# A change to a kernel

A Trainium2 kernel in Tile. Each change is traced through the code before it is run; then its result is given, and at the end why.

## The inputs

From the reference program:

~~~python
kernel_name = 'mk_gnn_resnorm_d4_gnn_r8_887f20'
~~~

The reference program's inputs, by name, type and shape:

~~~text
x: float32 [1250, 1024]
src: int32 [21250]
dst: int32 [21250]
L0_gnn_qmask: float32 [50, 60, 2]
L0_gnn_W1: float32 [1024, 512]
L0_gnn_b1: float32 [512]
L0_gnn_gate_w: float32 [4, 1024, 1]
L0_gnn_gate_b: float32 [4, 1]
L1_gnn_W_self0: float32 [1024, 1024]
L1_gnn_W_neigh0: float32 [1024, 1024]
L1_gnn_b0: float32 [1024]
L1_gnn_W_self1: float32 [1024, 1024]
L1_gnn_W_neigh1: float32 [1024, 1024]
L1_gnn_b1: float32 [1024]
L2_gnn_W: float32 [1024, 1024]
L2_gnn_a: float32 [1, 2048]
L3_gnn_W: float32 [1024, 1024]
L3_gnn_b: float32 [1024]
~~~

## The kernel

This version passes the check below. Parts that the changes do not touch are left out, as marked.

~~~python
import math
from contextlib import ExitStack
import concourse.bass as bass
import concourse.tile as tile
from concourse import mybir
F32 = mybir.dt.float32
F16 = mybir.dt.float16
BF16 = mybir.dt.bfloat16
I32 = mybir.dt.int32
U8 = mybir.dt.uint8
AF = mybir.ActivationFunctionType
OP = mybir.AluOpType
AX = mybir.AxisListType
PSUM = bass.MemoryType.PSUM
DRAM = bass.MemoryType.DRAM
P = 128
N = 1250
D = 1024
H = 512
E = 21250
EB = 125
NB = 170
NT = 10
KD = 8
NK = 4
SZ = [min(P, N - P * i) for i in range(NT)]
OFF = [P * i for i in range(NT)]
CH = [(0, 384, 0, 3), (384, 384, 3, 6), (768, 482, 6, 10)]
FW = 209
SUB = 64
GA = (0, 260)
GB = (260, 520)
HALF = [(0, 5, 0, 640), (5, 10, 640, 610)]
EG = [(0, 4, 0, 512, 2), (4, 8, 512, 512, 2), (8, 10, 1024, 226, 4)]
HC = [(0, 342), (342, 342), (684, 341)]
EPS = 1e-5
BG0, BG1, BG2, BG3, BG4, BG5, BG6 = 20, 3, 3, 1, 8, 1000, 1
class Scales:
    def __init__(self, split):
        p = (lambda e: 2.0 ** e) if split else (lambda e: 1.0)
        self.x = p(8)
        self.w = p(10)
        self.g = p(8)
        self.m = p(8)
        self.n = p(10)
        self.h = p(7)
        self.y = p(7)
        self.h2 = p(8)
        self.e = p(9)
        self.z = p(7)
class Net:
    def __init__(self, tc, a, split):
        self.tc, self.nc, self.a, self.split = tc, tc.nc, a, split
        self.s = Scales(split)
        self.parts = (0, 1) if split else (0,)
        self.nflag = 0
    def pair(self, pool, shape, tag, name):
        if self.split:
            return pool.tile([P, 2] + shape, F16, tag=tag, name=name)
        return pool.tile([P, 1] + shape, F32, tag=tag, name=name)
    def terms(self, lf, rf):
        if not self.split:
            return [(lf(0), rf(0))]
        return [(lf(0), rf(0)), (lf(0), rf(1)), (lf(1), rf(0))]
    def product(self, ps, terms, first=True, last=True):
        n = len(terms)
        for t, (l, r) in enumerate(terms):
            self.nc.tensor.matmul(ps, l, r, start=(first and t == 0), stop=(last and t == n - 1))
    def flag(self, sz):
        if not self.split:
            return None
        c = self.nflag
        self.nflag += 1
        assert c < self.FL.shape[1]
        return self.FL[:sz, c:c + 1]
    def cut(self, dst, src, scale, sz, watch=False, act_scale=None):
        nc = self.nc
        if not self.split:
            nc.vector.tensor_scalar(dst(0), src, scale, None, op0=OP.mult)
            return
        if isinstance(scale, float):
            nc.scalar.activation(dst(0), src, AF.Copy, scale=scale)
        else:
            nc.scalar.activation(dst(0), src, AF.Identity, scale=scale)
        nc.vector.scalar_tensor_tensor(dst(1), src, scale, dst(0), op0=OP.mult, op1=OP.subtract,
                                       accum_out=self.flag(sz) if watch else None)
    def setup(self, ctx):
        nc, tc = self.nc, self.tc
        self.cp = ctx.enter_context(tc.tile_pool(name="cp", bufs=1))
        self.pp = ctx.enter_context(tc.tile_pool(name="pp", bufs=6, space=PSUM))
        self.dp = ctx.enter_context(tc.tile_pool(name="dp", bufs=1, space=DRAM))
        cp = self.cp
        self.identf = cp.tile([P, P], F32, name="identf")
        jp = cp.tile([P, P], I32, name="jp")
        nc.gpsimd.iota(jp, pattern=[[1, P]], base=0, channel_multiplier=-1)
        nc.vector.tensor_scalar(self.identf, jp, 0.0, None, op0=OP.is_equal)
        self.ident = self.identf
        if self.split:
            self.ident = cp.tile([P, P], F16, name="ident")
            nc.vector.tensor_copy(self.ident, self.identf)
        self.epsc = cp.tile([P, 1], F32, name="epsc")
        nc.vector.memset(self.epsc, EPS)
        self.gb = cp.tile([P, NK], F32, name="gb")
        nc.sync.dma_start(self.gb, bass.AP(tensor=self.a["gate_b"].tensor, offset=0, ap=[[0, P], [1, NK]]))
        self.b0 = cp.tile([P, KD], F32, name="b0")
        nc.sync.dma_start(self.b0, self.a["b0"].rearrange("(m p) -> p m", p=P))
        if self.s.h != 1.0:
            nc.vector.tensor_scalar(self.b0, self.b0, self.s.h, None, op0=OP.mult)
        self.deg = cp.tile([P, NT], F32, name="deg")
        nc.vector.memset(self.deg, 1.0)
        self.al = cp.tile([P, NT], F32, name="al")
        self.ar = cp.tile([P, NT], F32, name="ar")
        nc.vector.memset(self.al, 0.0)
        nc.vector.memset(self.ar, 0.0)
        self.vars = cp.tile([P, 3, NT], F32, name="vars")
        nc.vector.memset(self.vars, 1.0)
        if self.split:
            self.FL = cp.tile([P, 128], F32, name="FL")
            nc.vector.memset(self.FL, 0.0)
        fc = F16 if self.split else F32
        self.Cd = self.dp.tile([N, N], fc, name="Cd")
        self.CTd = self.dp.tile([N, N], fc, name="CTd")
        self.RAd = self.dp.tile([N, H], F32, name="RAd")
        self.X1d = self.dp.tile([N, D], F32, name="X1d")
        self.X2d = self.dp.tile([N, D], F32, name="X2d")
        self.X3d = self.dp.tile([N, D], F32, name="X3d")
        self.ctp = ctx.enter_context(tc.tile_pool(name="ctp", bufs=1 if self.split else 2))
        self.rowp = ctx.enter_context(tc.tile_pool(name="rowp", bufs=2))
    def ps(self, name="ps"):
        return self.pp.tile([P, 512], F32, tag="ps", name=name)
    def tp(self, shape, dt, name="tp"):
        return self.pp.tile(shape, dt, tag="tp", name=name, bufs=2)
    def row(self, cols, name):
        nc = self.nc
        t = self.rowp.tile([P, N], F32, tag="row", name=name)
        for i0 in range(0, NT, 4):
            i1 = min(NT, i0 + 4)
            ps = self.tp([P, 512], F32, "prow")
            for i in range(i0, i1):
                nc.tensor.transpose(ps[:, (i - i0) * P:(i - i0) * P + SZ[i]],
                                    cols[i].to_broadcast([SZ[i], P]), self.identf[:SZ[i], :SZ[i]])
            e = min(N, i1 * P)
            nc.vector.tensor_copy(t[:, i0 * P:e], ps[:, :e - i0 * P])
        return t
    def load_b(self, name, n, tag="row"):
        t = self.rowp.tile([P, n], F32, tag=tag, name=name)
        ap = self.a[name]
        self.nc.sync.dma_start(t, bass.AP(tensor=ap.tensor, offset=ap.offset, ap=[[0, P], [1, n]]))
        return t
    def edges(self, bp):
        nc = self.nc
        ei = bp.tile([EB, 2, NB], I32, name="ei")
        nc.sync.dma_start(ei[:, 1], self.a["dst"])
        nc.sync.dma_start(ei[:, 0], self.a["src"])
        self.ef = bp.tile([EB, 2, NB], F32, name="ef")
        nc.vector.tensor_copy(self.ef, ei)
        w = FW + 1 if self.split else NT * P
        self.iota = bp.tile([P, w], F16, name="iota")
        nc.gpsimd.iota(self.iota, pattern=[[1, w]], base=0, channel_multiplier=0,
                       allow_small_or_imprecise_dtypes=True)
    def counts_banded(self, bp):
        nc, tc = self.nc, self.tc
        self.edges(bp)
        src, dst = self.ef[:, 0], self.ef[:, 1]
        r = bp.tile([EB, NB], F32, name="er")
        v = bp.tile([EB, NB], F32, name="ev")
        g = bp.tile([EB, NB], F32, name="eg")
        nc.vector.tensor_copy(r, src)
        nc.vector.memset(v, 1.0)
        for f in range(1, 6):
            nc.vector.tensor_scalar(g, src, float(FW * f), None, op0=OP.is_ge)
            nc.vector.scalar_tensor_tensor(r, g, -float(FW), r, op0=OP.mult, op1=OP.add)
            nc.vector.scalar_tensor_tensor(v, g, 16.0 ** f - 16.0 ** (f - 1), v, op0=OP.mult, op1=OP.add)
        over = bp.tile([P, 1], F32, name="over")
        nc.vector.memset(over, -(2.0 ** 24 - 1) * 2.0 ** 20)
        self.degs = self.cp.tile([P, 2, NT], F32, name="degs")
        nc.vector.memset(self.degs, 0.5)
        bands = []
        for n0 in range(0, N, SUB):
            n1 = min(N, n0 + SUB)
            lo, hi = ((n * E / N, 4.75 * math.sqrt(2e4 * n / N * (1 - n / N))) for n in (n0, n1))
            bands.append((n0, n1, max(0, math.floor((lo[0] - lo[1]) / EB)),
                          min(NB, math.ceil((hi[0] + hi[1]) / EB))))
        width = max(hi - lo for _, _, lo, hi in bands)
        iota2 = bp.tile([EB, width, SUB], F16, name="iota2")
        nc.gpsimd.iota(iota2, pattern=[[0, width], [1, SUB]], base=0, channel_multiplier=0,
                       allow_small_or_imprecise_dtypes=True)
        self.CT = self.ctp.tile([P, NT, N], F16, tag="ct", name="CT")
        S, targets, rows = {}, {}, {}
        def prepare(u):
            if u >= len(bands):
                return
            n0, n1, lo, hi = bands[u]
            nb, w = hi - lo, n1 - n0
            dsh = bp.tile([EB, width], F32, tag="dsh", name="dsh", bufs=2)
            nc.vector.tensor_scalar(dsh[:, :nb], dst[:, lo:hi], -float(n0), None, op0=OP.add)
            drep = bp.tile([EB, width, SUB], F16, tag="drep", name="drep", bufs=2)
            nc.scalar.activation(drep[:, :nb], dsh[:, :nb, None].to_broadcast([EB, nb, SUB]), AF.Copy)
            t = bp.tile([EB, width, SUB], BF16, tag="W", name="W", bufs=3)
            nc.vector.tensor_tensor(t[:, :nb], drep[:, :nb], iota2[:, :nb], op=OP.is_equal)
            targets[u] = t
# ... lines 202 to 204 left out
        def build(i):
            sz = SZ[i]
            ps = self.ps("psC")
            for u in range(per * i, min(per * (i + 1), len(bands))):
# ... lines 209 to 211 left out
                for b in range(lo, hi):
                    if b not in S:
                        S[b] = bp.tile([EB, FW], BF16, tag="S", name="S", bufs=14)
                        nc.vector.tensor_scalar(S[b], self.iota[:EB, :FW], r[:, b:b + 1], v[:, b:b + 1],
                                                op0=OP.is_equal, op1=OP.mult)
                        yield
                    nc.tensor.matmul(ps[r0:r1, :FW], t[:, b - lo, :r1 - r0], S[b], start=(b == lo),
                                     stop=(b == hi - 1))
                prepare(u + per)
            v32 = bp.tile([P, FW], I32, name="v32", tag="v32", bufs=2)
            nib = bp.tile([P, 2, FW], I32, name="nib", tag="nib", bufs=2)
            c16 = bp.tile([P, 6 * FW], F16, name="c16", tag="c16", bufs=2)
            nc.scalar.activation(v32[:sz], ps[:sz, :FW], AF.Copy)
            nc.scalar.activation(nib[:sz, 0].bitcast(F32), ps[:sz, :FW], AF.Relu, bias=over[:sz], scale=2.0 ** 20,
                                 accum_out=self.flag(sz))
            nc.vector.tensor_scalar(nib[:sz, 0], v32[:sz], 0x0F0F0F, None, op0=OP.bitwise_and)
# ... lines 228 to 235 left out
        def turn(i):
            sz, c16 = SZ[i], rows.pop(i)
            for j0, j1 in ((0, 8), (8, 10)):
                t = self.tp([P, 8, P], F16, "tpC")
                for j in range(j0, j1):
                    nc.tensor.transpose(t[:SZ[j], j - j0, :sz], c16[:sz, OFF[j]:OFF[j] + SZ[j]],
                                        self.ident[:sz, :sz])
                full = [j for j in range(j0, j1) if SZ[j] == P]
                nc.scalar.activation(self.CT[:, full[0]:full[-1] + 1, OFF[i]:OFF[i] + sz],
                                     t[:, :len(full), :sz], AF.Copy)
                if j1 == NT:
                    nc.scalar.activation(self.CT[:SZ[9], 9, OFF[i]:OFF[i] + sz], t[:SZ[9], 9 - j0, :sz],
                                         AF.Copy)
        return build, turn
    def counts_general(self, bp):
        nc = self.nc
        self.edges(bp)
        src, dst = self.ef[:, 0], self.ef[:, 1]
        cs = [(0, 418), (418, 416), (834, 416)]
        for i in range(NT):
            ps = [self.ps(f"psC{c}") for c in range(3)]
            for b in range(NB):
                s = bp.tile([EB, N], BF16, tag="S", name="S", bufs=3)
                w = bp.tile([EB, P], BF16, tag="W", name="W", bufs=3)
                nc.vector.tensor_scalar(s, self.iota[:EB, :N], src[:, b:b + 1], None, op0=OP.is_equal)
                nc.vector.tensor_scalar(w[:, :SZ[i]], self.iota[:EB, OFF[i]:OFF[i] + SZ[i]], dst[:, b:b + 1],
                                        None, op0=OP.is_equal)
                for c, (o, n) in enumerate(cs):
                    nc.tensor.matmul(ps[c][:SZ[i], :n], w[:, :SZ[i]], s[:, o:o + n], start=(b == 0),
                                     stop=(b == NB - 1))
            cr = bp.tile([P, N], F32, tag="cr", name="cr", bufs=2)
            for c, (o, n) in enumerate(cs):
                nc.vector.tensor_copy(cr[:SZ[i], o:o + n], ps[c][:SZ[i], :n])
            nc.vector.reduce_sum(self.deg[:SZ[i], i:i + 1], cr[:SZ[i]], axis=AX.X)
            nc.sync.dma_start(self.Cd[OFF[i]:OFF[i] + SZ[i], :], cr[:SZ[i]])
            for j in range(NT):
                t = self.tp([P, P], F32, "tpC")
                nc.tensor.transpose(t[:SZ[j], :SZ[i]], cr[:SZ[i], OFF[j]:OFF[j] + SZ[j]],
                                    self.identf[:SZ[i], :SZ[i]])
                ct = bp.tile([P, P], F32, tag="ctt", name="ctt", bufs=3)
                nc.vector.tensor_copy(ct[:SZ[j], :SZ[i]], t[:SZ[j], :SZ[i]])
                nc.sync.dma_start(self.CTd[OFF[j]:OFF[j] + SZ[j], OFF[i]:OFF[i] + SZ[i]], ct[:SZ[j], :SZ[i]])
    def ct(self, j):
        if self.split:
            return self.CT[:SZ[j], j]
        t = self.ctp.tile([P, N], F32, tag="ct", name="ctj")
        self.nc.sync.dma_start(t[:SZ[j]], self.CTd[OFF[j]:OFF[j] + SZ[j], :])
        return t[:SZ[j]]
    def ct3(self, j):
        t = self.ct(j)
        if not self.split:
            self.nc.vector.tensor_add(t[:, OFF[j]:OFF[j] + SZ[j]], t[:, OFF[j]:OFF[j] + SZ[j]],
                                      self.identf[:SZ[j], :SZ[j]])
        return t
    def c(self, d):
        if self.split:
            return self.C[:SZ[d], d]
        t = self.ctp.tile([P, N], F32, tag="ct", name="cd")
        self.nc.sync.dma_start(t[:SZ[d]], self.Cd[OFF[d]:OFF[d] + SZ[d], :])
        return t[:SZ[d]]
    def load_counts(self, d, name, plus=False):
        nc = self.nc
        t = self.ctp.tile([P, NT, N], F16, tag="ct", name=name)
        for j in range(NT):
            nc.sync.dma_start(t[:SZ[j], j], d[OFF[j]:OFF[j] + SZ[j], :])
        if plus:
            for j in range(NT):
                nc.vector.tensor_add(t[:SZ[j], j, OFF[j]:OFF[j] + SZ[j]], t[:SZ[j], j, OFF[j]:OFF[j] + SZ[j]],
                                     self.ident[:SZ[j], :SZ[j]])
        return t
    def refine(self, y, d, pool, name):
        nc = self.nc
        t = pool.tile(list(y.shape), F32, name=name, tag=name)
        nc.vector.tensor_mul(t, y, y)
        nc.vector.tensor_mul(t, t, d)
        nc.vector.tensor_scalar(t, t, -0.5, 1.5, op0=OP.mult, op1=OP.add)
        nc.vector.tensor_mul(y, y, t)
    def degrees(self):
# ... lines 314 to 316 left out
        d1 = cp.tile([P, NT], F32, name="d1")
        nc.vector.tensor_scalar(d1, self.deg, 1.0, None, op0=OP.max)
        self.dinv1 = cp.tile([P, NT], F32, name="dinv1")
        nc.vector.reciprocal(self.dinv1, d1)
        dis = cp.tile([P, NT], F32, name="dis")
        nc.scalar.activation(dis, self.dinv1, AF.Sqrt)
        self.refine(dis, d1, cp, "nr")
        d3 = cp.tile([P, NT], F32, name="d3")
        nc.vector.tensor_scalar(d3, self.deg, 1.0, None, op0=OP.add)
        i3 = cp.tile([P, NT], F32, name="i3")
        nc.vector.reciprocal(i3, d3)
        self.dinv3 = cp.tile([P, NT], F32, name="dinv3")
        nc.scalar.activation(self.dinv3, i3, AF.Sqrt)
        self.refine(self.dinv3, d3, cp, "nr")
        def scaled(x, f, name):
            t = cp.tile([P, NT], F32, name=name)
            nc.vector.tensor_scalar(t, x, f, None, op0=OP.mult)
            return t
        self.disg = scaled(dis, s.g, "disg")
# ... lines 336 to 339 left out
    def norm(self, r, sz, pool, stat=None):
        nc = self.nc
        st = pool.tile([P, 2, 6], F32, tag="st", name="st", bufs=2)
        for c in range(2):
            nc.vector.bn_stats(st[:sz, c], r[:sz, c * 512:(c + 1) * 512])
        mean, y = self.moments(st, sz, pool, stat)
        nc.vector.tensor_scalar(r[:sz], r[:sz], mean, y, op0=OP.subtract, op1=OP.mult)
    def moments(self, st, sz, pool, stat):
        nc = self.nc
        mv = pool.tile([P, 2], F32, tag="mv", name="mv", bufs=2)
        nc.vector.bn_aggr(mv[:sz], st[:sz].rearrange("p a b -> p (a b)"))
        if stat is not None and self.split:
            nc.gpsimd.tensor_copy(stat[:sz], mv[:sz, 1:2])
        q = pool.tile([P, 4], F32, tag="q", name="q", bufs=2)
        v, sd, y, t = (q[:sz, c:c + 1] for c in range(4))
        nc.scalar.activation(sd, mv[:sz, 1:2], AF.Sqrt, bias=self.epsc[:sz])
        nc.vector.tensor_scalar(v, mv[:sz, 1:2], EPS, None, op0=OP.add)
        nc.vector.reciprocal(y, sd)
        nc.vector.scalar_tensor_tensor(t, y, v, y, op0=OP.mult, op1=OP.mult)
        nc.vector.tensor_scalar(t, t, -0.5, 1.5, op0=OP.mult, op1=OP.add)
        nc.vector.tensor_mul(y, y, t)
        return mv[:sz, 0:1], y
    def transposed(self, src, i, dst):
        nc, sz = self.nc, SZ[i]
        nb = 8 if self.split else 4
        for p in self.parts:
            for m0 in range(0, KD, nb):
                t = self.tp([P, nb, P], F16 if self.split else F32, "tpX")
                for m in range(nb):
                    nc.tensor.transpose(t[:, m, :sz], src[:sz, p, (m0 + m) * P:(m0 + m + 1) * P],
                                        self.ident[:sz, :sz])
                nc.vector.tensor_copy(dst(p, m0, m0 + nb), t[:, :, :sz])
    def weight_rows(self, name, k, pool, tag, watch=True):
        nc = self.nc
        st = self.rp.tile([P, D], F32, tag="r", name="wst")
        nc.sync.dma_start(st, self.a[name][k * P:(k + 1) * P, :])
        w = self.pair(pool, [D], tag, f"w_{name}")
        self.cut(lambda p: w[:, p], st, self.s.w, P, watch=watch)
        return w
    def weight_cols(self, name, m, pool, tag):
        nc = self.nc
        st = self.rp.tile([P, KD, P], F32, tag="r", name="wst")
        nc.sync.dma_start(st, self.a[name][:, m * P:(m + 1) * P].rearrange("(k p) n -> p k n", p=P))
        w = self.pair(pool, [KD, P], tag, f"w_{name}")
        self.cut(lambda p: w[:, p].rearrange("p k n -> p (k n)"), st.rearrange("p k n -> p (k n)"), self.s.w, P,
                 watch=True)
        return w
    def layer0(self, ctx):
        nc, tc, s, a = self.nc, self.tc, self.s, self.a
        left, right = ExitStack(), ExitStack()
        bp = ExitStack()
        cb = left.enter_context(tc.tile_pool(name="cb", bufs=1))
        gp = right.enter_context(tc.tile_pool(name="gp", bufs=NT, side="right"))
        mp = [right.enter_context(tc.tile_pool(name="mp0", bufs=NT, side="right"))]
# ... lines 394 to 398 left out
        bp = bp_ctx.enter_context(tc.tile_pool(name="bp", bufs=1, side="right"))
        self.staged = 0
        def stage(shape, name):
            self.staged += 1
            if self.staged % 7 < 4:
                return bp.tile(shape, F32, name=name, tag="st", bufs=4)
            return mp[0].tile(shape, F32, name=name, tag="mt", bufs=3)
        xT = {(h, k): self.pair(bp, [640], f"xT{h}{k}", "xTp") for h in range(2) for k in range(KD)}
        W1U = self.pair(bp, [KD, 8 + H], "W1U", "W1U")
        V = bp.tile([P, 4, 8], F32, name="V")
        bS = bp.tile([P, 8 + H], F32, name="bS")
        b1c = bp.tile([P, 4], F32, name="b1c")
        us = bp.tile([P, 72], F32, name="us")
        nc.scalar.dma_start(V, a["V"].rearrange("(t p) v -> p t v", p=P))
        nc.scalar.dma_start(bS[:, 8:], bass.AP(tensor=a["b1h"].tensor, offset=0, ap=[[0, P], [1, H]]))
        nc.scalar.dma_start(b1c, a["b1h"].rearrange("(t p) -> p t", p=P))
        def load_w1(k):
            ws = stage([P, H], "w1")
            nc.sync.dma_start(ws, a["W1"][k * P:(k + 1) * P, :])
            return lambda: self.cut(lambda p: W1U[:, p, k, 8:], ws, s.w, P)
        def load_x(h, k):
            _, _, c0, w = HALF[h]
            st = stage([P, 640], "xs")
            nc.sync.dma_start(st[:, :w], a["xT"][k * P:(k + 1) * P, c0:c0 + w])
            return lambda: self.cut(lambda p: xT[h, k][:, p, :w], st[:, :w], s.x, P)
        def loads():
            todo = [(load_w1, (k,)) for k in range(KD)] + [(load_x, (h, k)) for h in range(2) for k in range(KD)]
            ready = []
            for f, args in todo:
                if len(ready) == 7:
                    yield ready.pop(0)
                ready.append(f(*args))
            yield from ready
        w1t = {}
        for c in range(2):
            for t in range(4):
                w1t[c, t] = mp[0].tile([P, 512], F32, name="w1t", tag="M0")
                nc.sync.dma_start(w1t[c, t], a["W1T"][t * P:(t + 1) * P, c * 512:(c + 1) * 512])
        def gate_rows():
            ut = [mp[0].tile([8, 512], F32, name="ut", tag="mt", bufs=3) for c in range(2)]
            ub = mp[0].tile([8, 1], F32, name="ub", tag="qb", bufs=2 * NT)
            for c in range(2):
                ps = self.ps("put")
                for t in range(4):
                    nc.tensor.matmul(ps[:8], V[:, t], w1t[c, t], start=(t == 0), stop=(t == 3))
                nc.scalar.activation(ut[c], ps[:8], AF.Copy)
            ps = self.ps("pub")
            for t in range(4):
                nc.tensor.matmul(ps[:8, :1], V[:, t], b1c[:, t:t + 1], start=(t == 0), stop=(t == 3))
            nc.scalar.activation(ub, ps[:8, :1], AF.Copy)
            pu = self.ps("pu")
            for k in range(KD):
                nc.tensor.transpose(pu[:, k * 8:k * 8 + 8], ut[k // 4][:, (k % 4) * P:(k % 4 + 1) * P],
                                    self.identf[:8, :8])
            nc.tensor.transpose(pu[:, 64:72], ub.to_broadcast([8, P]), self.identf[:8, :8])
            nc.vector.tensor_copy(us, pu[:, :72])
            nc.vector.tensor_copy(bS[:, :8], us[:, 64:72])
            if self.split:
                self.cut(lambda p: W1U[:, p, :, :8], us[:, :64].rearrange("p (k v) -> p k v", v=8), s.w, P)
            else:
                nc.vector.tensor_copy(W1U[:, 0, :, :8], us[:, :64].rearrange("p (k v) -> p k v", v=8))
        G = [gp.tile([P, 8 + H], F32, tag="G", name="G") for _ in range(NT)]
        Gp = {}
        def project(c0, c1, tiles):
            late = None
            for i in tiles:
                ps = self.ps("psx")
                sz, o = SZ[i], ps[:SZ[i], :c1 - c0]
                h = i // 5
                q = OFF[i] - HALF[h][2]
                for k in range(KD):
                    self.product(o, self.terms(lambda p: xT[h, k][:, p, q:q + sz], lambda p: W1U[:, p, k, c0:c1]),
                                 k == 0, k == KD - 1)
                    if k == 2 and late:
                        late()
                    yield
                late = lambda i=i, sz=sz, o=o: nc.vector.scalar_tensor_tensor(
                    G[i][:sz, c0:c1], o, 1.0 / (s.x * s.w), bS[:sz, c0:c1], op0=OP.mult, op1=OP.add)
            late()
        def split_g(part):
            c0, c1 = (GA, GB)[part]
            for i in range(NT):
                t = self.pair(self.gp2 if part else gp, [c1 - c0], f"Gp{part}", f"Gp{part}")
                self.cut(lambda p: t[:SZ[i], p], G[i][:SZ[i], c0:c1], self.disg[:SZ[i], i:i + 1], SZ[i])
                Gp[part, i] = t
        def gates(k):
            row = self.row([G[i][:SZ[i], k:k + 1] for i in range(NT)], "prow")
            qb = []
            for j in range(NT):
                q = mp[0].tile([P, 1], F32, tag="qb", name="qb", bufs=2 * NT)
                nc.vector.tensor_add(q[:SZ[j]], G[j][:SZ[j], 4 + k:5 + k], self.gb[:SZ[j], k:k + 1])
                qb.append(q)
            return row, qb
        def matrix(k, h, row, qb):
            _, _, c0, w = HALF[h]
            out = []
            for j in range(NT):
                sz = SZ[j]
                t = mp[0].tile([P, 640], F32, tag="mt", name="mt", bufs=3)
                nc.scalar.activation(t[:sz, :w], row[:sz, c0:c0 + w], AF.Tanh, bias=qb[j][:sz])
                m = self.pair(mp[h], [640], f"M{h}", f"M{h}")
                if self.split:
                    nc.vector.scalar_tensor_tensor(t[:sz, :w], t[:sz, :w], s.m, self.ct(j)[:, c0:c0 + w],
                                                   op0=OP.mult, op1=OP.mult)
                    nc.scalar.activation(m[:sz, 0, :w], t[:sz, :w], AF.Copy)
                    nc.vector.tensor_sub(m[:sz, 1, :w], t[:sz, :w], m[:sz, 0, :w])
                else:
                    nc.vector.tensor_mul(m[:sz, 0, :w], t[:sz, :w], self.ct(j)[:, c0:c0 + w])
                out.append(m)
            return out
        ld = loads()
        first = next(ld)
        if not self.split:
            for i in range(NT):
                nc.gpsimd.dma_start(self.RAd[OFF[i]:OFF[i] + SZ[i], :], a["x"][OFF[i]:OFF[i] + SZ[i], :H])
            gate_rows()
            first()
            for f in ld:
                f()
        else:
            def cuts(n):
                for _ in range(n):
                    f = next(ld, None)
                    if f:
                        f()
                    yield
            def copies():
                for i in range(NT):
                    nc.gpsimd.dma_start(self.RAd[OFF[i]:OFF[i] + SZ[i], :], a["x"][OFF[i]:OFF[i] + SZ[i], :H])
            def background():
                for _ in range(BG0):
                    yield
                first()
                for _ in cuts(7):
                    for _ in range(BG1):
                        yield
                gate_rows()
                for _ in cuts(8):
                    for _ in range(BG2):
                        yield
                pr = project(*GA, range(NT))
                for u, _ in enumerate(pr):
                    if u < 8 * BG3:
                        next(x1)
                    yield
                yield from project(*GB, range(NT))
            x1 = cuts(100)
            bg = background()
            n = 0
            for i in range(NT):
                for u, _ in enumerate(build(i)):
                    if i and u == BG4:
                        turn(i - 1)
                    n += 1
                    for _ in range(1 if n < BG5 else BG6):
                        next(bg, None)
            copies()
            turn(NT - 1)
            for j in range(NT):
                nc.gpsimd.dma_start(self.CTd[OFF[j]:OFF[j] + SZ[j], :], self.CT[:SZ[j], j])
        if not self.split:
            for _ in project(*GA, range(NT)):
                pass
        self.degrees()
        row, qb = gates(0)
        M = [None, None]
        if self.split:
            M[0] = matrix(0, 0, row, qb)
        split_g(0)
        for _ in bg if self.split else project(*GB, range(NT)):
            pass
        for i in range(NT):
            nc.gpsimd.dma_start(self.RAd[OFF[i]:OFF[i] + SZ[i], :], G[i][:SZ[i], 8:], accum_op=OP.add)
        bp_ctx.close()
        left.close()
        self.rp = ctx.enter_context(tc.tile_pool(name="rp", bufs=4))
        self.hlp = ctx.enter_context(tc.tile_pool(name="hlp", bufs=2))
        self.s1 = ctx.enter_context(tc.tile_pool(name="s1", bufs=NT))
        mp.append(right.enter_context(tc.tile_pool(name="mp1", bufs=NT, side="right", reuse_waits="tile")))
        self.gp2 = right.enter_context(tc.tile_pool(name="gp2", bufs=NT, side="right"))
        if not self.split:
            M[0] = matrix(0, 0, row, qb)
        M[1] = matrix(0, 1, row, qb)
# ... lines 582 to 584 left out
        st0 = self.cp.tile([P, NT, 3, 6], F32, name="st0")
        for k in range(NK):
            last = k == NK - 1
            if k == 1:
                for i in range(NT):
                    r = self.rp.tile([P, H], F32, tag="r", name="ra")
                    nc.sync.dma_start(r[:SZ[i]], self.RAd[OFF[i]:OFF[i] + SZ[i], :])
                    nc.vector.bn_stats(st0[:SZ[i], i, 0], r[:SZ[i]])
            if last:
                for i in range(NT):
                    r = self.rp.tile([P, H], F32, tag="r", name="xh")
                    nc.sync.dma_start(r[:SZ[i]], a["x"][OFF[i]:OFF[i] + SZ[i], H:])
                    nc.gpsimd.tensor_add(G[i][:SZ[i], 8:], G[i][:SZ[i], 8:], r[:SZ[i]])
            for part, (c0, c1) in enumerate((GA, GB)):
                if last and part == 0:
                    c0 = 8
                g0 = (GA, GB)[part][0]
                for h in range(2):
                    i0, i1, o0, _ = HALF[h]
# ... lines 604 to 610 left out
                    for i in range(i0, i1):
# ... lines 612 to 620 left out
                        nc.vector.scalar_tensor_tensor(G[i][:sz, c0:c1], o, self.diso[:sz, i:i + 1],
                                                       G[i][:sz, c0:c1], op0=OP.mult, op1=OP.add)
                        if last:
                            nc.vector.bn_stats(st0[:sz, i, 1 + part], G[i][:sz, c0:c1])
                        if last and part:
                            X1.append(self.close0(i, G[i], st0[:, i], b1r))
                    if part and not last:
                        M[h] = matrix(k + 1, h, row, qb)
                if part == 0 and not last:
                    row, qb = gates(k + 1)
                if part == 0 and last:
                    b1r = self.load_b("b1", D)
                    self.degr = self.row([self.dinv1[:SZ[i], i:i + 1] for i in range(NT)], "degr")
                if not last:
                    split_g(part)
        right.close()
        return X1
    def close0(self, i, G, st, b1r):
        nc, s, sz = self.nc, self.s, SZ[i]
        rows = slice(OFF[i], OFF[i] + sz)
        r = self.rp.tile([P, D], F32, tag="r", name="r0")
        nc.sync.dma_start(r[:sz, :H], self.RAd[rows, :])
        mv, y = self.moments(st, sz, self.cp, self.vars[:, 0, i:i + 1])
        nc.vector.tensor_scalar(r[:sz, H:], G[:sz, 8:], mv, y, op0=OP.subtract, op1=OP.mult)
        nc.vector.tensor_scalar(r[:sz, :H], r[:sz, :H], mv, y, op0=OP.subtract, op1=OP.mult)
        x1 = self.slot([D], "X1")
        self.cut(lambda p: x1[:sz, p], r[:sz], s.n, sz)
        nc.gpsimd.tensor_add(r[:sz], r[:sz], b1r[:sz])
        nc.gpsimd.dma_start(self.X1d[rows, :], r[:sz])
        return x1
    def slot(self, shape, name):
        return self.pair(self.s1, shape, "s1", name)
    def layer1a(self, X1):
        nc, tc, s = self.nc, self.tc, self.s
        with tc.tile_pool(name="big", bufs=1, side="right") as big:
            XT = self.pair(big, [KD, N], "XT", "XT")
            ZT = self.pair(big, [KD, N], "ZT", "ZT")
            self.gather_t(X1, self.ct, self.degr, lambda m, c: (lambda p, i0, i1: ZT[:, p, m, i0:i1]), 1)
            for i in range(NT):
                self.transposed(X1[i], i, lambda p, m0, m1: XT[:, p, m0:m1, OFF[i]:OFF[i] + SZ[i]])
            hT = [self.slot([KD, P], "hT") for _ in range(NT)]
            for m in range(KD):
                ws = self.weight_cols("Ws0", m, self.s4, "s4")
                wn = self.weight_cols("Wn0", m, self.s4, "s4")
                for o, w, i0, i1 in CH:
                    ps = self.ps("psh")
                    self.product(ps[:, :w], [t for W, X in ((ws, XT), (wn, ZT)) for k in range(KD)
                                             for t in self.terms(lambda p: W[:, p, k],
                                                                 lambda p: X[:, p, k, o:o + w])])
                    t = self.tmp.tile([P, 512], F32, tag="tmp", name="th")
                    nc.scalar.activation(t[:, :w], ps[:, :w], AF.Relu, bias=self.b0[:, m:m + 1],
                                         scale=s.h / (s.n * s.w))
                    for i in range(i0, i1):
# ... lines 674 to 678 left out
    def gather_t(self, X, ct, row, dst, kind):
        nc = self.nc
        ms = [(0, 1)] + [(m,) for m in range(2, KD)]
        for grp in ms:
            pss = {m: [self.ps(f"psz{c}") for c in range(3)] for m in grp}
            for j in range(NT):
                c_ = ct(j)
                for m in grp:
                    for p in self.parts:
                        for c, (o, w, _, _) in enumerate(CH):
                            nc.tensor.matmul(pss[m][c][:, :w], X[j][:SZ[j], p, m * P:(m + 1) * P], c_[:, o:o + w],
                                             start=(j == 0 and p == 0), stop=(j == NT - 1 and p == self.parts[-1]))
            for m in grp:
                for c, (o, w, i0, i1) in enumerate(CH):
                    t = self.tmp.tile([P, 512], F32, tag="tmp", name="tz")
                    nc.vector.tensor_mul(t[:, :w], pss[m][c][:, :w], row[:, o:o + w])
                    d = dst(m, c)
                    pieces = [(o, o + w)] if kind == 1 else [(OFF[i], OFF[i] + SZ[i]) for i in range(i0, i1)]
                    for b0, b1 in pieces:
                        q = t[:, b0 - o:b1 - o]
                        if self.split:
                            nc.scalar.activation(d(0, b0, b1), q, AF.Copy)
                            nc.vector.tensor_sub(d(1, b0, b1), q, d(0, b0, b1))
                        else:
                            nc.vector.tensor_copy(d(0, b0, b1), q)
    def layer1b(self, hT):
        nc, tc, s = self.nc, self.tc, self.s
        s5 = self.s5
        Wn = [self.weight_rows("Wn1", k, *((self.s4, "s4") if k < 4 else (s5, "s5"))) for k in range(KD)]
        Y = []
        for i in range(NT):
            sz = SZ[i]
            y = self.pair(s5, [D], "s5", "y1")
            for c in range(2):
                ps = self.ps("psy")
                self.product(ps[:sz], [t for k in range(KD) for t in self.terms(
                    lambda p: hT[i][:, p, k, :sz], lambda p: Wn[k][:, p, c * 512:(c + 1) * 512])])
                self.cut(lambda p: y[:sz, p, c * 512:(c + 1) * 512], ps[:sz], s.y / (s.h * s.w), sz)
            Y.append(y)
        UA = self.attention_rows()
        Ws = [self.weight_rows("Ws1", k, s5, "s5") for k in range(KD)]
        XT = []
        pend = None
        for i in range(NT):
            sz = SZ[i]
            rows = slice(OFF[i], OFF[i] + sz)
            r = self.rp.tile([P, D], F32, tag="r", name="r1")
            nc.sync.dma_start(r[:sz], self.X1d[rows, :])
            for c in range(2):
                cs = slice(c * 512, (c + 1) * 512)
# ... lines 729 to 734 left out
                nc.vector.scalar_tensor_tensor(r[:sz, cs], ps[:sz], self.dinvy[:sz, i:i + 1], r[:sz, cs],
                                               op0=OP.mult, op1=OP.add)
            for c in range(2):
                cs = slice(c * 512, (c + 1) * 512)
                ps = self.ps("pss")
                self.product(ps[:sz], [t for k in range(KD) for t in self.terms(
                    lambda p: hT[i][:, p, k, :sz], lambda p: Ws[k][:, p, cs])])
                nc.vector.scalar_tensor_tensor(r[:sz, cs], ps[:sz], 1.0 / (s.h * s.w), r[:sz, cs], op0=OP.mult,
# ... lines 743 to 747 left out
            for u, dst in ((0, self.al), (1, self.ar)):
                junk = self.tmp.tile([P, D], BF16, tag="tmp", name="junk")
# ... lines 750 to 755 left out
    def attention_rows(self):
        nc = self.nc
        a2 = [self.rowp.tile([P, D], F32, tag="row", name=f"a2{u}") for u in range(2)]
        for u in range(2):
            nc.sync.dma_start(a2[u], bass.AP(tensor=self.a["a2"].tensor, offset=u * D, ap=[[0, P], [1, D]]))
        cols = self.cp.tile([P, 2, KD], F32, name="uac")
        for k in range(KD):
            st = self.rp.tile([P, D], F32, tag="r", name="w2st")
            nc.sync.dma_start(st, self.a["W2"][k * P:(k + 1) * P, :])
            for u in range(2):
                junk = self.tmp.tile([P, D], BF16, tag="tmp", name="junk")
                nc.vector.scalar_tensor_tensor(junk, st, 1.0, a2[u], op0=OP.mult, op1=OP.mult,
                                               accum_out=cols[:, u, k:k + 1])
        UA = []
        for u in range(2):
            t = self.rowp.tile([P, D], F32, tag="row", name=f"ua{u}")
# ... lines 772 to 779 left out
    def layer2(self, XT):
        nc, tc, s = self.nc, self.tc, self.s
        s5 = self.s5
        W = [self.weight_rows("W2", k, *((self.s4, "s4") if k < 4 else (s5, "s5"))) for k in range(KD)]
# ... lines 784 to 786 left out
        nar = self.cp.tile([P, 2, NT], F32, name="nar")
        nc.vector.tensor_scalar(nar[:, 0], self.ar, -1.0, None, op0=OP.mult)
        nc.vector.tensor_scalar(nar[:, 1], self.ar, -0.1, None, op0=OP.mult)
        ET = {}
        def weights(g):
            _, _, c0, w, per = EG[g]
            for d in range(NT):
                sz = SZ[d]
                if d % per == 0:
                    t = (s5.tile([P, per, 2, w], F16, tag="s5", name="ET") if self.split else
                         s5.tile([P, per, 1, w], F32, tag="s5", name="ET"))
                ET[g, d] = t[:, d % per]
                e = [self.tmp.tile([P, 512], F32, tag="tmp", name=f"te{u}") for u in range(2)]
# ... lines 800 to 814 left out
        HH = []
# ... lines 816 to 833 left out
        for i in range(NT):
# ... lines 835 to 839 left out
            r = self.rp.tile([P, D], F32, tag="r", name="r2")
            nc.sync.dma_start(r[:sz], self.X2d[rows, :])
            rinv = self.cp.tile([P, 1], F32, tag="rinv", name="rinv", bufs=2)
            for c in (2, 0, 1):
# ... lines 844 to 851 left out
                t = [self.tmp.tile([P, 512], F32, tag="tmp", name=f"tl{u}") for u in range(2)]
# ... lines 853 to 865 left out
    def layer3(self, X3, W3):
# ... lines 867 to 869 left out
        ZT = [self.slot([KD, P], "ZT3") for _ in range(NT)]
        self.gather_t(X3, self.ct3, dr,
                      lambda m, c: (lambda p, b0, b1: ZT[b0 // P][:, p, m, :b1 - b0]), 2)
        for i in range(NT):
            sz = SZ[i]
            rows = slice(OFF[i], OFF[i] + sz)
            r = self.rp.tile([P, D], F32, tag="r", name="r3")
            nc.sync.dma_start(r[:sz], self.X3d[rows, :])
            for c in range(2):
# ... lines 879 to 882 left out
                t = self.tmp.tile([P, 512], F32, tag="tmp", name="to")
# ... lines 884 to 888 left out
    def verdict(self, keep):
        nc, cp = self.nc, self.cp
        nf = self.FL.shape[1]
        K = nf + 3 * NT + 3 * NT
        ck = cp.tile([P, K], F32, name="ck")
# ... lines 894 to 907 left out
        two = cp.tile([P, 2], F32, name="two")
        nc.vector.reduce_sum(two[:, 0:1], ck, axis=AX.X)
        nc.vector.reduce_sum(two[:, 1:2], self.deg, axis=AX.X)
        ones = cp.tile([P, 1], F32, name="ones")
# ... lines 912 to 914 left out
        v = cp.tile([1, 2], F32, name="v2")
# ... lines 916 to 920 left out
    def run(self, keep=None):
        tc = self.tc
        with ExitStack() as ctx:
            self.setup(ctx)
            X1 = self.layer0(ctx)
            self.tmp = ctx.enter_context(tc.tile_pool(name="tmp", bufs=4))
            self.s4 = ctx.enter_context(tc.tile_pool(name="s4", bufs=4))
            hT = self.layer1a(X1)
            self.s5 = ctx.enter_context(tc.tile_pool(name="s5", bufs=20, side="right"))
            XT = self.layer1b(hT)
# ... lines 931 to 934 left out
_IN = ["xT", "x", "src", "dst", "W1", "W1T", "V", "b1h", "gate_b", "Ws0", "Wn0", "b0", "Ws1", "Wn1", "b1", "W2",
       "a2", "W3", "b3"]
def program(tc, a):
    nc = tc.nc
    with tc.tile_pool(name="kp", bufs=1) as kp:
        keep = kp.tile([1, 1], I32, name="keep")
        Net(tc, a, True).run(keep)
        again = nc.values_load(keep[0:1, 0:1], min_val=0, max_val=1)
    with tc.If(again > 0):
        Net(tc, a, False).run()
def kernel(x, src, dst, L0_gnn_qmask, L0_gnn_W1, L0_gnn_b1, L0_gnn_gate_w, L0_gnn_gate_b, L1_gnn_W_self0,
# ... lines 946 to 963 left out
    a = {k: nc.dram_tensor(k, v.shape, mybir.dt.from_np(v.dtype), kind="ExternalInput").ap()
         for k, v in arrays.items()}
    a["out"] = nc.dram_tensor("out", (N, D), F32, kind="ExternalOutput").ap()
# ... lines 967 to 971 left out
~~~

## The check

Each version is built for the chip and then run in the instruction-level simulator with its race detector on. The run must end, and the outputs must be finite and agree with the reference within bounds. A version can fail by a data race, a semaphore race, a deadlock, NaN or inf, wrong values, a read of memory that it has not written, or a refusal by the build. The simulator fills memory that was never written with NaN and refuses most reads of bytes that still belong to an earlier tile. Tile gives a tile its slot at its first write; tiles of one tag take their slots in the order in which the code first writes them, while other ready work may be reordered; a deadlock over slots is found when the kernel is built. The race detector takes semaphore waits and drains, with what follows from them, as order. Queue order serves between TensorE's matmuls and transposes, except in the row-tile case below; on another engine it does not order a compute instruction's write after an earlier compute instruction's read, whatever the distance. It also counts as data races, when nothing orders them, two engines on one PSUM bank and 32-partition quadrant, reads included; two matmuls from different row tiles of one tiling mode into one bank and quadrant; and two Pool instructions in which different Q7 cores both read or both write the same 16 partitions, the cores being counted from each operand's start partition. A wait on an engine's compute instruction covers its earlier compute instructions. Most reads of SBUF or PSUM bytes last written under another tensor's name are refused, padding included.

## Change 1, to the kernel above

~~~diff
--- before.py
+++ after.py
@@ -34,7 +34,7 @@
 EG = [(0, 4, 0, 512, 2), (4, 8, 512, 512, 2), (8, 10, 1024, 226, 4)]
 HC = [(0, 342), (342, 342), (684, 341)]
 EPS = 1e-5
-BG0, BG1, BG2, BG3, BG4, BG5, BG6 = 20, 3, 3, 1, 8, 1000, 1
+BG0, BG1, BG2, BG3, BG4, BG5, BG6 = 4, 3, 3, 4, 8, 1000, 1
 class Scales:
     def __init__(self, split):
         p = (lambda e: 2.0 ** e) if split else (lambda e: 1.0)
@@ -101,9 +101,9 @@
         self.epsc = cp.tile([P, 1], F32, name="epsc")
         nc.vector.memset(self.epsc, EPS)
         self.gb = cp.tile([P, NK], F32, name="gb")
-        nc.sync.dma_start(self.gb, bass.AP(tensor=self.a["gate_b"].tensor, offset=0, ap=[[0, P], [1, NK]]))
+        nc.scalar.dma_start(self.gb, bass.AP(tensor=self.a["gate_b"].tensor, offset=0, ap=[[0, P], [1, NK]]))
         self.b0 = cp.tile([P, KD], F32, name="b0")
-        nc.sync.dma_start(self.b0, self.a["b0"].rearrange("(m p) -> p m", p=P))
+        nc.scalar.dma_start(self.b0, self.a["b0"].rearrange("(m p) -> p m", p=P))
         if self.s.h != 1.0:
             nc.vector.tensor_scalar(self.b0, self.b0, self.s.h, None, op0=OP.mult)
         self.deg = cp.tile([P, NT], F32, name="deg")
@@ -164,13 +164,12 @@
         src, dst = self.ef[:, 0], self.ef[:, 1]
         r = bp.tile([EB, NB], F32, name="er")
         v = bp.tile([EB, NB], F32, name="ev")
-        g = bp.tile([EB, NB], F32, name="eg")
-        nc.vector.tensor_copy(r, src)
-        nc.vector.memset(v, 1.0)
-        for f in range(1, 6):
-            nc.vector.tensor_scalar(g, src, float(FW * f), None, op0=OP.is_ge)
-            nc.vector.scalar_tensor_tensor(r, g, -float(FW), r, op0=OP.mult, op1=OP.add)
-            nc.vector.scalar_tensor_tensor(v, g, 16.0 ** f - 16.0 ** (f - 1), v, op0=OP.mult, op1=OP.add)
+        q = bp.tile([EB, NB], F32, name="eq")
+        mid, big = (FW - 1) // 2, 1.5 * 2.0 ** 23
+        nc.vector.tensor_scalar(q, src, -float(mid), 1.0 / FW, op0=OP.add, op1=OP.mult)
+        nc.vector.tensor_scalar(q, q, big, big, op0=OP.add, op1=OP.subtract)
+        nc.vector.scalar_tensor_tensor(r, q, -float(FW), src, op0=OP.mult, op1=OP.add)
+        nc.vector.tensor_scalar(v.bitcast(I32), q, 2.0 ** 25, 127 * 2.0 ** 23, op0=OP.mult, op1=OP.add)
         over = bp.tile([P, 1], F32, name="over")
         nc.vector.memset(over, -(2.0 ** 24 - 1) * 2.0 ** 20)
         self.degs = self.cp.tile([P, 2, NT], F32, name="degs")
@@ -424,16 +423,19 @@
         def loads():
             todo = [(load_w1, (k,)) for k in range(KD)] + [(load_x, (h, k)) for h in range(2) for k in range(KD)]
             ready = []
-            for f, args in todo:
+            for n, (f, args) in enumerate(todo):
+                if n == 2 * KD:
+                    load_w1t()
                 if len(ready) == 7:
                     yield ready.pop(0)
                 ready.append(f(*args))
             yield from ready
         w1t = {}
-        for c in range(2):
-            for t in range(4):
-                w1t[c, t] = mp[0].tile([P, 512], F32, name="w1t", tag="M0")
-                nc.sync.dma_start(w1t[c, t], a["W1T"][t * P:(t + 1) * P, c * 512:(c + 1) * 512])
+        def load_w1t():
+            for c in range(2):
+                for t in range(4):
+                    w1t[c, t] = mp[0].tile([P, 512], F32, name="w1t", tag="M0")
+                    nc.sync.dma_start(w1t[c, t], a["W1T"][t * P:(t + 1) * P, c * 512:(c + 1) * 512])
         def gate_rows():
             ut = [mp[0].tile([8, 512], F32, name="ut", tag="mt", bufs=3) for c in range(2)]
             ub = mp[0].tile([8, 1], F32, name="ub", tag="qb", bufs=2 * NT)
@@ -441,11 +443,13 @@
                 ps = self.ps("put")
                 for t in range(4):
                     nc.tensor.matmul(ps[:8], V[:, t], w1t[c, t], start=(t == 0), stop=(t == 3))
+                    yield
                 nc.scalar.activation(ut[c], ps[:8], AF.Copy)
             ps = self.ps("pub")
             for t in range(4):
                 nc.tensor.matmul(ps[:8, :1], V[:, t], b1c[:, t:t + 1], start=(t == 0), stop=(t == 3))
             nc.scalar.activation(ub, ps[:8, :1], AF.Copy)
+            yield
             pu = self.ps("pu")
             for k in range(KD):
                 nc.tensor.transpose(pu[:, k * 8:k * 8 + 8], ut[k // 4][:, (k % 4) * P:(k % 4 + 1) * P],
@@ -511,10 +515,11 @@
         if not self.split:
             for i in range(NT):
                 nc.gpsimd.dma_start(self.RAd[OFF[i]:OFF[i] + SZ[i], :], a["x"][OFF[i]:OFF[i] + SZ[i], :H])
-            gate_rows()
             first()
             for f in ld:
                 f()
+            for _ in gate_rows():
+                pass
         else:
             def cuts(n):
                 for _ in range(n):
@@ -532,17 +537,19 @@
                 for _ in cuts(7):
                     for _ in range(BG1):
                         yield
-                gate_rows()
                 for _ in cuts(8):
                     for _ in range(BG2):
                         yield
-                pr = project(*GA, range(NT))
-                for u, _ in enumerate(pr):
-                    if u < 8 * BG3:
-                        next(x1)
+                more = cuts(8)
+                for u, _ in enumerate(project(*GB, range(5))):
+                    if u % BG3 == 0:
+                        next(more, None)
                     yield
-                yield from project(*GB, range(NT))
-            x1 = cuts(100)
+                for _ in gate_rows():
+                    next(more, None)
+                    yield
+                yield from project(*GA, range(NT))
+                yield from project(*GB, range(5, NT))
             bg = background()
             n = 0
             for i in range(NT):
~~~

### Trace

1. Hunks in order.
 - `BG0` goes 20 to 4 and `BG3` 1 to 4. `BG3` changes meaning, from an upper bound to a modulus.
 - The `gb` and `b0` loads move from the sync queue to the scalar queue.
 - `counts_banded`: `g` and its five-step loop are replaced by `q`, two rounding ops, one `r` op, and one write of `v` through `bitcast(I32)`.
 - `loads`: at `n == 2 * KD` it calls `load_w1t()`. The eight `w1t` tiles (tag `M0`, 10 slots) are now loaded there.
 - `gate_rows` becomes a generator with nine yields (PSUM tag `ps`, SBUF tags `mt` and `qb`).
 - Fallback path: `gate_rows` runs after all cuts.
 - `background`: the order becomes `project(GB, 0..4)`, `gate_rows`, `project(GA, all)`, `project(GB, 5..9)`. `x1` becomes `more`.

2. `gb` and `b0`. Each has one DMA writer into its own `cp` tile, and Tile supplies the semaphores. The Trainium skill's DMA page counts the ACT queue as HWDGE, with plain copies allowed. The scaling of `b0` waits on its DMA. Closed.

3. New `q`. With mid = 104:
 - src 0 gives -0.4976, which rounds to 0. src 208 gives 0.4976, also 0. src 209 gives 0.5024, which is 1.
 - src 1249 gives 5.478, which is 5.
 - Adding 1.5·2^23 leaves a spacing of 1, so fp32 rounding gives an integer and the subtraction is exact.
 - `r = src - 209q` is exact.

4. New `v`. The integer is q·2^25 + 127·2^23 = (127+4q)·2^23.
 - For q = 5 it is 147·2^23, about 1.23e9. That is below 2^31 and needs only eight significant bits. Could fp32 arithmetic spoil it, since the skill's VectorE page says integers are exact only below 2^24? Not here, because a multiple of 2^23 with an 8-bit factor is exact in fp32.
 - Read as F32 the bits are 2^(4q) = 16^q, the old value. `v` is one tile, written and read under one name, and all EB rows are written. Closed.

5. Is `w1t` filled before it is read?
 - `next(ld)` number k yields item k-1, and the generator stops inside trip n = k+6. Trip n = 16 is reached on call 10.
 - `first` is call 1, `cuts(7)` is calls 2 to 8 and `cuts(8)` is 9 to 16. So `load_w1t` runs within the second group, before `gate_rows`.
 - On the fallback, `for f in ld` exhausts the generator first. Eight tiles fit in ten `M0` slots. Closed.

6. Can `ut` deadlock on `mt`, which has three slots?
 - `more` takes one cut at u = 0, 4, ..., 28. The eight remaining cuts are all written before `project(GB, 0..4)` ends at u = 39.
 - `ut` therefore follows the readers of every staged `mt` tile. This is looser than before.

7. Inputs of `project(GB, 0..4)`. It reads `xT[0, k]`, items 8 to 15, cut by call 16. It reads `W1U` columns 260 to 519, from items 0 to 7, and `bS[:, 260:520]`, loaded by DMA. It does not need the gate columns. `project(GA)` reads `W1U[..., :8]` and `bS[:, :8]`, and follows `gate_rows`. Its h = 1 inputs are cut by then. Closed.

8. PSUM. `put`, `pub` and `pu` share the six `ps` slots with `psC` and `psx`. At most one `psC`, two `psx` (current and late) and a gate tile are open at a time. `late()` runs when each `project` ends. No cycle appears.

9. Is `project(GA)` finished before `gates(0)` and `split_g(0)` read it? The remainder, `for _ in bg if self.split`, is drained only after `split_g(0)`. Everything before that must fit within the `next(bg, None)` calls made in the build loop.
 - Each yield of `build` gives one call, since `BG5` = 1000 and `BG6` = 1.
 - The printed yield stands under `if b not in S`. Bands overlap, start at 0 and end at `NB` (at n = 1250 the square root is 0 and hi = 170). Each b is created once unless entries are dropped, giving 170 calls.

10. Old cost: 20 + 7·3 + 8·3 = 65, plus 10·8 = 80, makes 145 yields. The final `late()` comes on call 146. With 170 calls GA was complete, with 24 calls to spare.

11. New cost:
 - 4 + 21 + 24 = 49.
 - `project(GB, 0..4)` adds 40, giving 89.
 - `gate_rows` adds 8 + 1, giving 98.
 - GA tile i at k yields on call 98 + 8i + k + 1. Tile 0 starts at 99, tile 4 ends at 138 and tile 9 ends at 178. The last `late()` needs call 179.
 - Call 170 is tile 8 at k = 7. The `late` for tile 8 is due at k = 2 of tile 9, so it has not run. Tile 9 has not begun.

12. What then reads those bytes? `gates(0)` takes `G[i][:SZ[i], 0:1]` for all ten tiles and transposes them, and reads `G[j][:, 4:5]` in `tensor_add`. `split_g(0)` cuts columns 0 to 259. `G[8]` and `G[9]` have no writer yet: the early GB pass covers tiles 0 to 4 only, and GB 5..9 is still in `bg`. Tracking cannot order a read after a write that is traced later. The read meets a tile never written.

13. Could unseen lines change the count? `build` has left-out lines (209 to 211 and 228 to 235), and 202 to 204 of `counts_banded` are also missing. Nine further yields, or S entries rebuilt per row tile, would carry GA over the limit. No printed line shows either.

14. Weighing. The arithmetic of `v`, the deferred `w1t` and the slot use all hold. The background budget does not: 179 calls are needed and the printed code supplies 170. The forecast is that `gates(0)` reads `G[8]` and `G[9]` before any write, on every schedule. The remaining doubt is a hidden yield.

Verdict before the run: it reads memory that it has not written, or goes out of bounds (chance of passing: 30 in 100).

### Result

The version read memory that it had not written, or went out of bounds.

~~~text
RuntimeError: Attempt to read data for sbuf tensor G_179 (id: 63) accessed memory that's uninitialized
~~~

## Trying a fix

Steps 11 and 12 found this. Tensor `G_179` is a `G` tile, likely of rows 8 or 9, read by `gates(0)` because GA needs 179 calls and gets 170. A repair must finish GA before `gates(0)`, whatever the build yields.

~~~diff
--- before.py
+++ after.py
@@ -550,5 +550,7 @@
                     yield
                 yield from project(*GA, range(NT))
+                done.append(True)
                 yield from project(*GB, range(5, NT))
+            done = []
             bg = background()
             n = 0
@@ -567,4 +569,7 @@
             for _ in project(*GA, range(NT)):
                 pass
+        else:
+            while not done:
+                next(bg)
         self.degrees()
         row, qb = gates(0)
~~~

`done` is filled only after the final `late()` of GA, so every column that `gates(0)` and `split_g(0)` read has a writer traced earlier. About nine calls are added. The rest of GB still drains before its accumulating DMAs. No new tile or slot appears, and `psC` is finished by then. The remaining risk is a hidden fault in the integer write of `v` or in the left-out lines. Chance of passing: 88 in 100.

The patched version passed the check.

The pass confirms that completing GA before `gates(0)` ends the refused read; the patched version was not run on a chip. The patch cures the fault; about nine calls of the background, with the rest of GA, move from after `split_g(0)` to before `degrees()`. "rows 8 or 9" should be tiles 8 or 9. The reader `gates(0)` is inferred, and "gets 170" rests partly on left-out lines. The `v` rewrite and moved loads were not tested alone.

## Why change 1 failed

The deciding rule comes from the code: a generator's work exists only once it is advanced, and Tile orders accesses as they are traced, so a write traced later cannot serve an earlier read. Before the change the smaller part of the background up to the end of GA, with GA's last `late()` on call 146, protected these reads. A chip would be harmed, because the emitted program takes gates and `Gp0` from stale SBUF bytes (not run).

The trace in hindsight. The forecast of the trace was right, and steps 9 to 12 decided it. The old order had 24 calls to spare under 170; the new one is 9 over. The 170 in step 9 rested on left-out lines of `build`. The failing result settles step 13's doubt: hidden yields did not cover the shortfall. The patched version no longer depends on that count.

To carry over. When work is moved inside a generator that is interleaved by counted `next(..., None)` calls, add up the yields up to each result that is read before the generator is drained, and compare the sum with the calls supplied, or advance the generator to that point before the read.
